# A change to a kernel

A Trainium2 kernel in Tile for eight cores. Each change is traced through the code before it is run; then its result is given, and at the end why.

## The inputs

From the reference program:

~~~python
kernel_name = 'mk_decoder_preln_d1_seqx_r4_c810b8'
~~~

The reference program's inputs, by name, type and shape, before any split over the cores:

~~~text
x: bfloat16 [4, 512, 512]
ctx_512: bfloat16 [4, 512, 128]
L0_attn_w_norm: bfloat16 [512]
L0_attn_W_in: bfloat16 [2576, 512]
L0_attn_w_conv: bfloat16 [1024, 1, 4]
L0_attn_dt_bias: bfloat16 [16]
L0_attn_A_log: bfloat16 [16]
L0_attn_W_h2i: bfloat16 [1024, 16]
L0_attn_W_out: bfloat16 [512, 1024]
L0_ffn_gate_w: bfloat16 [512, 16]
L0_ffn_expert_bias: bfloat16 [16]
L0_ffn_shared_gate_w: bfloat16 [512, 256]
L0_ffn_shared_up_w: bfloat16 [512, 256]
L0_ffn_shared_down_w: bfloat16 [256, 512]
L0_ffn_experts_gate_up: bfloat16 [16, 512, 512]
L0_ffn_experts_down: bfloat16 [16, 256, 512]
~~~

## The kernel

This version passes the check below. Parts that the changes do not touch are left out, as marked.

~~~python
import concourse.bass as bass
import concourse.tile as tile
from concourse import mybir
from concourse.dve_ops import TENSOR_MUL_SAT, TENSOR_SCALAR_MUL_SAT
from concourse.masks import make_identity
from concourse.replica_groups import get_cc_xor_peer_info
BF = mybir.dt.bfloat16
F32 = mybir.dt.float32
I32 = mybir.dt.int32
F16 = mybir.dt.float16
AF = mybir.ActivationFunctionType
OP = mybir.AluOpType
AX = mybir.AxisListType
GROUPS = [list(range(8))]
BIG = 3.0e38
LN_EPS = 1e-5
RMS_EPS = 1.1920929e-07
def input_shard_spec():
    return {
        "x": (("core_a", "core_b"), None, None),
        "ctx_512": (("core_a", "core_b"), None, None),
    }
def kernel(tc, ins, outs):
# ... lines 24 to 27 left out
    const = tc.alloc_tile_pool(name="const", bufs=1)
    def T(shape, dt, name):
        return const.tile(shape, dt, name=name)
    early = tc.alloc_tile_pool(name="early", bufs=1)
    def E(shape, dt, name):
        return early.tile(shape, dt, name=name)
# ... lines 34 to 80 left out
    gw = T([128, 4, 16], BF, "gw")
# ... lines 82 to 84 left out
    NE = 9
    GU = T([128, NE + 1, 4, 512], BF, "GU")
    DN = T([128, NE + 1, 2, 512], BF, "DN")
# ... lines 88 to 90 left out
    def load_experts(lo, hi):
        for e in range(lo, hi):
            nc.sync.dma_start(out=GU[:, e, :, :], in_=ins["L0_ffn_experts_gate_up"][e, :, :].rearrange("(k p) f -> p k f", p=128))
            nc.sync.dma_start(out=DN[:, e, :, :], in_=ins["L0_ffn_experts_down"][e, :, :].rearrange("(k p) d -> p k d", p=128))
# ... lines 95 to 97 left out
    identf = T([128, 128], F32, "identf")
    make_identity(nc, identf[:])
    ident = T([128, 128], BF, "ident")
# ... lines 101 to 110 left out
    ones = T([128, 128], BF, "ones")
    nc.vector.memset(ones[:], 1.0)
    ci = T([1, 40], I32, "ci")
    for i, v in ((32, 1), (33, 256), (34, 4), (35, 2), (36, 768), (37, 260)):
        nc.vector.memset(ci[:, i : i + 1], v)
    cmin = T([1, 32], F32, "cmin")
# ... lines 117 to 122 left out
    iot2 = T([128, 512], F16, "iot2")
    sgs = [T([128, 2, 260], BF, "sg%d" % i) for i in range(3)]
# ... lines 125 to 128 left out
    gwf = T([128, 4, 16], F32, "gwf")
# ... lines 130 to 175 left out
    KT = T([128, 4, 2, 512], BF, "KT")
    def evac(eng, out_ap, in_ap):
        if eng == "v":
            nc.vector.tensor_copy(out=out_ap, in_=in_ap)
        else:
            nc.scalar.copy(out=out_ap, in_=in_ap)
    ps1 = tc.alloc_tile_pool(name="ps1", bufs=1, space=bass.MemoryType.PSUM)
    def trp(shape, name="tr"):
        return ps1.tile(shape, BF, name=name, tag="tr", bufs=3)
    def mmp(shape, name="mm"):
        return ps1.tile(shape, F32, name=name, tag="mm", bufs=4)
# ... lines 187 to 221 left out
    pm = ps1.tile([128, 512], F32, name="pm", tag="pm", bufs=1)
    def xi(t):
        p = mmp([128, 512])
        for k in range(4):
            nc.tensor.matmul(p[:], lhsT=WxiT[:, k, t * 128 : (t + 1) * 128], rhs=xnT[:, k, :], start=(k == 0), stop=(k == 3))
        evac("v", xip[:, t, 4:516], p[:])
    def conv(t):
        pc = mmp([128, 512])
        for j in range(4):
            nc.tensor.matmul(pc[:], lhsT=diag[:, t * 4 + j, :], rhs=xip[:, t, 1 + j : 513 + j], start=(j == 0), stop=(j == 3))
        nc.scalar.activation(out=xs_i[:, t, :], in_=pc[:], func=AF.Silu)
    def mean(t):
        nc.tensor.matmul(pm[:], lhsT=selm[:, t, :, :].rearrange("p h n -> p (h n)"), rhs=xs_i[:, t, :], start=(t == 0), stop=(t == 3))
    def wz_T(q, eng):
        pt = trp([128, 4, 2, 128])
        for k in range(4):
            for r in range(2):
                nc.tensor.transpose(pt[:, k, r, :], Wz[:, 2 * q + r, k * 128 : (k + 1) * 128], ident[:])
        evac(eng, WzT[:, :, q * 256 : (q + 1) * 256].rearrange("p k (r c) -> p k r c", r=2), pt[:])
    zs = E([128, 8, 256], BF, "zs")
    def z_proj(q):
        p = mmp([128, 2, 256])
        for r in range(2):
            it = 2 * q + r
            for k in range(4):
                nc.tensor.matmul(
                    p[:, r, :], lhsT=WzT[:, k, it * 128 : (it + 1) * 128], rhs=xnT[:, k, bass.ds(s_pe * 256, 256)],
                    start=(k == 0), stop=(k == 3),
                )
        nc.scalar.activation(out=zs[:, 2 * q : 2 * q + 2, :], in_=p[:], func=AF.Silu)
    def wo_T(q, eng):
        pt = trp([128, 2, 4, 128])
        for r in range(2):
            it = 2 * q + r
            for t in range(4):
                nc.tensor.transpose(pt[:, r, t, :], Wo[:, t, it * 128 : (it + 1) * 128], ident[:])
        evac(eng, WoT[:, 2 * q : 2 * q + 2, :], pt[:].rearrange("p r t c -> p r (t c)"))
    def wh_T(hg, eng):
        pt = trp([8, 8, 128])
        for it in range(8):
            nc.tensor.transpose(pt[:, it, :], Wh[:, it, hg * 8 : (hg + 1) * 8], ident[:])
        evac(eng, WhT[:, hg, :], pt[:].rearrange("p t c -> p (t c)"))
# ... lines 264 to 279 left out
    nc.gpsimd.memset(ctxp[:, :, :, 16:32], 0.0)
    nc.gpsimd.memset(ctxp[:, :, :, 16:17], 1.0)
    nc.gpsimd.tensor_copy(out=ctxp[:, :, :, 0:16], in_=ctx[:].rearrange("p t (h d) -> p t h d", d=16))
    ksq = E([128, 4, 128], F32, "ksq")
    nc.gpsimd.tensor_tensor(out=ksq[:], in0=ctx[:], in1=ctx[:], op=OP.mult)
    x1 = T([128, 2, 512], F32, "x1")
    qp = T([128, 2, 2, 4, 4, 32], BF, "qp")
    V = T([128, 4, 8, 17], BF, "V")
    nc.gpsimd.tensor_copy(out=V[:], in_=ctxp[:, :, :, 0:17])
    nc.gpsimd.tensor_copy(out=gwf[:], in_=gw[:])
    nc.gpsimd.tensor_scalar(out=ebf[:], in0=ebias[:], scalar1=0.5, scalar2=None, op0=OP.add)
    nc.gpsimd.affine_select(
        out=tri[:], in_=ones[:], pattern=[[1, 128]], compare_op=OP.is_ge, fill=0.0, base=0, channel_multiplier=-1
    )
    nc.gpsimd.iota(iot1[:], pattern=[[1, 16]], base=0, channel_multiplier=0, allow_small_or_imprecise_dtypes=True)
    nc.gpsimd.iota(iot2[:], pattern=[[1, 512]], base=1, channel_multiplier=0, allow_small_or_imprecise_dtypes=True)
    for a in sgs:
        nc.gpsimd.memset(a[:], 0.0)
    onef = E([128, 128], F32, "onef")
    nc.gpsimd.memset(onef[:], 1.0)
# ... lines 300 to 328 left out
    py = mmp([8, 512])
# ... lines 330 to 383 left out
    def keys():
        pt = trp([128, 2, 4, 128])
        for j in range(2):
            for kt in range(4):
                nc.tensor.transpose(pt[:, j, kt, :], ctxp[:, kt, 4 * j : 4 * j + 4, :].rearrange("p h c -> p (h c)"), ident[:])
        for r in range(4):
            evac("a", KT[32 * r : 32 * r + 32, r, :, :], pt[32 * r : 32 * r + 32].rearrange("p j t c -> p j (t c)"))
# ... lines 391 to 394 left out
    def inv_std(rs, var, eps):
        nc.vector.tensor_scalar(out=rs, in0=var, scalar1=eps[0], scalar2=eps[1], op0=OP.mult, op1=OP.add)
        nc.gpsimd.tensor_tensor(out=rs, in0=rs, in1=nhalf[:, 0:1], op=OP.pow)
    def out_proj(t):
        po = mmp([128, 512])
        for it in range(8):
            nc.tensor.matmul(po[:], lhsT=gT[:, it, t * 128 : (t + 1) * 128], rhs=WoT[:, it, :], start=(it == 0), stop=(it == 7))
        nc.vector.tensor_tensor(out=x1[:, t, :], in0=po[:], in1=xres[:, t, :], op=OP.add)
    def queries(t):
        nc.vector.bn_stats(out=st1[:, t, :], in_=x1[:, t, :])
        nc.vector.bn_aggr(out=mv1[:, t, :], in_=st1[:, t, :])
        inv_std(rs1[:, t : t + 1], mv1[:, t, 1:2], (16.0, 16.0 * LN_EPS))
        for j in range(2):
            nc.vector.tensor_scalar(
                out=qp[:, t, j, :, :, 0:16].rearrange("p g r d -> p r g d"),
                in0=x1[:, t, j * 256 : (j + 1) * 256].rearrange("p (r g d) -> p r g d", r=4, g=4),
                scalar1=mv1[:, t, 0:1], scalar2=rs1[:, t : t + 1], op0=OP.subtract, op1=OP.mult,
            )
    def q_transposes(t, tp):
        for j in range(2):
            for g in range(4):
                nc.tensor.transpose(tp[:, j, g, :], qp[:, t, j, g, :, :].rearrange("p r c -> p (r c)"), ident[:])
        nc.vector.tensor_copy(out=qT[:, t, :, :, :], in_=tp[:])
# ... lines 418 to 425 left out
    on, k256, k4, k2, k768, k260 = nc.values_load_multi_w_load_instructions(
        ci[0:1, 32:38], engines=engs, min_val=1, max_val=768, skip_runtime_bounds_check_because="constants"
    )[1]
# ... lines 429 to 432 left out
    ps2 = tc.alloc_tile_pool(name="ps2", bufs=1, space=bass.MemoryType.PSUM, reuse_waits="tile")
    x2 = T([128, 2, 512], F32, "x2")
    pp = tc.alloc_tile_pool(name="pp", bufs=1, reuse_waits="tile")
    def L(shape, dt, name):
        return pp.tile(shape, dt, name=name)
    GU2 = L([128, 16 - NE, 4, 512], BF, "GU2")
    DN2 = L([128, 16 - NE, 2, 512], BF, "DN2")
    for e in range(NE, 16):
        nc.sync.dma_start(out=GU2[:, e - NE, :, :], in_=ins["L0_ffn_experts_gate_up"][e, :, :].rearrange("(k p) f -> p k f", p=128))
        nc.sync.dma_start(out=DN2[:, e - NE, :, :], in_=ins["L0_ffn_experts_down"][e, :, :].rearrange("(k p) d -> p k d", p=128))
    W = [(GU, DN, e) if e < NE else (GU2, DN2, e - NE) for e in range(16)]
    st2 = L([128, 2, 8, 6], F32, "st2")
    mv2 = L([128, 2, 2], F32, "mv2")
    rs2 = L([128, 2], F32, "rs2")
    rh2 = L([128, 2], F32, "rh2")
    x2T = L([128, 2, 4, 128], F32, "x2T")
    hb = L([128, 2, 4, 128], BF, "hb")
    hT = L([128, 4, 256], BF, "hT")
    sco = L([128, 2, 16], F32, "sco")
    cen = L([128, 2, 16], F32, "cen")
    lgt = L([128, 2, 16], F32, "lgt")
    bia = L([128, 2, 16], F32, "bia")
# ... lines 455 to 458 left out
    after = L([128, 2, 2, 16], F32, "after")
    sel = L([128, 2, 32], BF, "sel")
    comb = L([128, 2, 2, 16], F32, "comb")
    wsl = L([128, 2, 2], F32, "wsl")
    den = L([128, 2], F32, "den")
    def small(shape, name, dt=F32):
        return ps2.tile(shape, dt, name=name, tag="O", bufs=2)
    PTs, Os = {}, {}
    def scores(t, kv, gp):
        j, r = kv // 4, kv % 4
        S = ps2.tile([128, 4, 2, 128], F32, name="S", tag="S", bufs=3)
        for kt in range(4):
            nc.tensor.matmul(
                S[:, kt, :, :], lhsT=KT[:, r, j, kt * 128 : (kt + 1) * 128],
                rhs=qT[:, t, j, 2 * gp : 2 * gp + 2, :], start=True, stop=True,
            )
        PT = pp.tile([128, 4, 2, 128], BF, name="PT", tag="PT", bufs=3)
        nc.scalar.activation(out=PT[:], in_=S[:], func=AF.Exp)
        PTs[t, kv, gp] = PT
    def values(t, kv, gp):
        if gp == 0:
            Os[t, kv] = small([128, 4, 17], "O")
        O, PT = Os[t, kv], PTs.pop((t, kv, gp))
        for g in range(2):
            for kt in range(4):
                nc.tensor.matmul(
                    O[:, 2 * gp + g, :], lhsT=PT[:, kt, g, :], rhs=V[:, kt, kv, :], start=(kt == 0), stop=(kt == 3)
                )
        if gp == 0:
            return
        rd = pp.tile([128, 4, 1], F32, name="rd", tag="rd", bufs=2)
        nc.vector.reciprocal(out=rd[:], in_=O[:, :, 16:17])
        at = pp.tile([128, 4, 16], F32, name="at", tag="at", bufs=2)
        nc.vector.tensor_tensor(out=at[:], in0=O[:, :, 0:16], in1=rd[:].to_broadcast([128, 4, 16]), op=OP.mult)
        c = slice(kv * 64, (kv + 1) * 64)
        nc.vector.tensor_tensor(out=x2[:, t, c], in0=x1[:, t, c], in1=at[:].rearrange("p g d -> p (g d)"), op=OP.add)
        nc.vector.bn_stats(out=st2[:, t, kv, :], in_=x2[:, t, c])
        if kv % 2:
            k = kv // 2
            px = small([128, 144], "px")
            nc.tensor.transpose(px[:, 0:128], x2[:, t, k * 128 : (k + 1) * 128], identf[:])
            nc.vector.tensor_copy(out=x2T[:, t, k, :], in_=px[:, 0:128])
            pxs[t, k] = px
    pxs = {}
    def logits(t, k):
        plg = pxs.pop((t, k))[:, 128:144]
        nc.tensor.matmul(plg, lhsT=x2T[:, t, k, :], rhs=gwf[:, k, :], start=True, stop=True)
        if k == 0:
            nc.vector.tensor_copy(out=lgt[:, t, :], in_=plg)
        elif k < 3:
            nc.vector.tensor_tensor(out=lgt[:, t, :], in0=lgt[:, t, :], in1=plg, op=OP.add)
        return plg
    def route(t):
        nc.vector.bn_aggr(out=mv2[:, t, :], in_=st2[:, t, :, :].rearrange("p a b -> p (a b)"))
        inv_std(rs2[:, t : t + 1], mv2[:, t, 1:2], (1.0, LN_EPS))
        nc.gpsimd.tensor_scalar(out=rh2[:, t : t + 1], in0=rs2[:, t : t + 1], scalar1=-0.5, scalar2=None, op0=OP.mult)
        nc.vector.scalar_tensor_tensor(
            out=cen[:, t, :], in0=gcs[:], scalar=mv2[:, t, 0:1], in1=lgt[:, t, :], op0=OP.mult, op1=OP.subtract
        )
        plg = logits(t, 3)
        nc.vector.tensor_tensor(out=cen[:, t, :], in0=cen[:, t, :], in1=plg, op=OP.subtract)
        nc.scalar.activation(out=sco[:, t, :], in_=cen[:, t, :], func=AF.Tanh, scale=rh2[:, t : t + 1])
        nc.vector.scalar_tensor_tensor(
            out=bia[:, t, :], in0=sco[:, t, :], scalar=0.5, in1=ebf[:], op0=OP.mult, op1=OP.add
        )
        nc.vector.max(out=m8[:, t, :], in_=bia[:, t, :])
        nc.vector.max_index(out=i8[:, t, :], in_max=m8[:, t, :], in_values=bia[:, t, :])
        nc.vector.tensor_copy(out=i8f[:, t, 0:2], in_=i8[:, t, 0:2])
        nc.vector.tensor_tensor(
            out=oh[:, t, :, :], in0=iot1[:].unsqueeze(1).to_broadcast([128, 2, 16]),
            in1=i8f[:, t, 0:2].unsqueeze(2).to_broadcast([128, 2, 16]), op=OP.is_equal,
        )
        nc.vector.tensor_tensor(
            out=after[:, t, :, :], in0=iot1[:].unsqueeze(1).to_broadcast([128, 2, 16]),
            in1=i8f[:, t, 0:2].unsqueeze(2).to_broadcast([128, 2, 16]), op=OP.is_gt,
        )
        nc.vector.tensor_tensor(out=sel[:, t, 0:16], in0=oh[:, t, 0, :], in1=oh[:, t, 1, :], op=OP.add)
        nc.vector.tensor_tensor(out=sel[:, t, 16:32], in0=after[:, t, 0, :], in1=after[:, t, 1, :], op=OP.add)
    def hidden(t):
        nc.vector.tensor_scalar(
            out=hb[:, t, :, :], in0=x2[:, t, :].rearrange("p (k d) -> p k d", k=4), scalar1=mv2[:, t, 0:1],
            scalar2=rs2[:, t : t + 1], op0=OP.subtract, op1=OP.mult,
        )
        ph = small([128, 4, 128], "ph", BF)
        for k in range(4):
            nc.tensor.transpose(ph[:, k, :], hb[:, t, k, :], ident[:])
        if t:
            nc.scalar.copy(out=hT[:, :, t * 128 : (t + 1) * 128], in_=ph[:])
        else:
            nc.vector.tensor_copy(out=hT[:, :, t * 128 : (t + 1) * 128], in_=ph[:])
    def weights(t):
        nc.vector.tensor_scalar(out=sco[:, t, :], in0=sco[:, t, :], scalar1=0.5, scalar2=0.5, op0=OP.mult, op1=OP.add)
        nc.vector.tensor_tensor(
            out=comb[:, t, :, :], in0=oh[:, t, :, :], in1=sco[:, t, :].unsqueeze(1).to_broadcast([128, 2, 16]), op=OP.mult
        )
        nc.vector.tensor_reduce(out=wsl[:, t, :], in_=comb[:, t, :, :], axis=AX.X, op=OP.add)
        nc.vector.tensor_tensor(out=den[:, t : t + 1], in0=wsl[:, t, 0:1], in1=wsl[:, t, 1:2], op=OP.add)
        nc.vector.tensor_scalar(out=den[:, t : t + 1], in0=den[:, t : t + 1], scalar1=1e-20, scalar2=None, op0=OP.add)
        nc.vector.reciprocal(out=den[:, t : t + 1], in_=den[:, t : t + 1])
        nc.vector.tensor_scalar(out=wsl[:, t, :], in0=wsl[:, t, :], scalar1=den[:, t : t + 1], scalar2=None, op0=OP.mult)
    def guard(t):
        with tc.If(unsafe):
            for j in range(2):
                for g in range(4):
                    for r in range(4):
                        pS = ps2.tile([128, 512], F32, name="pS", tag="S", bufs=3)
                        nc.tensor.matmul(pS[:], lhsT=qT[:, t, j, g, :], rhs=KT[:, r, j, :], start=True, stop=True)
                        nc.vector.tensor_reduce(out=rmx[:, j, g, r : r + 1], in_=pS[:], axis=AX.X, op=OP.max)
            nc.vector.tensor_scalar(
                out=qp[:, t, :, :, :, 16].rearrange("p b c d -> p (b c) d"), in0=rmx[:].rearrange("p b c d -> p (b c) d"),
                scalar1=-1.0, scalar2=None, op0=OP.mult,
            )
            q_transposes(t, small([128, 2, 4, 128], "tq", BF))
    q_transposes(0, small([128, 2, 4, 128], "tq", BF))
    guard(0)
    queries(1)
    q_transposes(1, small([128, 2, 4, 128], "tq", BF))
    units = [(t, kv, gp) for t in range(2) for kv in range(8) for gp in range(2)]
    for i, unit in enumerate(units):
        scores(*unit)
        if i == 5:
            guard(1)
        if i:
            values(*units[i - 1])
        if i > 1:
            t, kv, gp = units[i - 2]
            if gp == 1 and kv % 2 and kv < 7:
                logits(t, kv // 2)
        if i >= 15:
            g, d, e = (W + [(GU, DN, NE)])[i - 15]
            nc.tensor.keepalive_nop([nc.tensor.lower_ap(g[:, e, 3, 508:512]), nc.tensor.lower_ap(d[:, e, 1, 508:512])])
        if i == 20:
            route(0)
            hidden(0)
            weights(0)
    values(*units[-1])
    route(1)
    hidden(1)
    ps2.release()
    ps3 = tc.alloc_tile_pool(name="ps3", bufs=1, space=bass.MemoryType.PSUM, reuse_waits="tile")
    def bank(tag, bufs, name, shape=(128, 4, 128), dt=F32):
        return ps3.tile(list(shape), dt, name=name, tag=tag, bufs=bufs)
    B = [ps3.tile([128, 2, 256], F32, name="B%d" % i, tag="B%d" % i, bufs=1) for i in range(6)]
    YY = ps3.tile([128, 4, 256], F32, name="YY", tag="YY", bufs=1)
    Bf = [b[:].rearrange("p a b -> p (a b)") for b in B]
    YYf = YY[:].rearrange("p a b -> p (a b)")
    xs2 = L([128, 4, 768], BF, "xs2")
    xg = [L([128, 4, 256], BF, "xg%d" % i) for i in range(3)]
    YT = L([128, 4, 768], BF, "YT")
    P = L([128, 2, 512], BF, "P")
    P1 = L([128, 2, 512], BF, "P1")
    PW = L([128, 2, 512], BF, "PW")
    PW1 = L([128, 2, 512], BF, "PW1")
    prod = L([128, 2, 2, 16], F32, "prod")
    pj = L([128, 2, 2], F32, "pj")
    Q = L([128, 2, 4, 128], BF, "Q")
    Yb = L([128, 4, 512], BF, "Yb")
    mine = L([128, 2, 512], BF, "mine")
    aS = L([128, 2, 256], BF, "aS")
    nc.gpsimd.memset(xs2[:, :, 512:514], 0.0)
    engs = [mybir.EngineType.PE, mybir.EngineType.DVE, mybir.EngineType.Activation]
    sp = [nc.tensor.shape_register(e) for e in range(16)]
    sa = [nc.scalar.shape_register(e) for e in range(32)]
    sv = [nc.vector.shape_register(e) for e in range(32)]
    aTs = [L([128, 2, 256], BF, "aT%d" % i) for i in range(3)]
    s_x, s_up, s_silu, s_mul, s_down, s_put, s_as, s_q, s_qe, s_yt, s_ye, s_yv, s_acc, s_mine = [
        tc.alloc_semaphore("s_" + n)
        for n in ("x", "up", "silu", "mul", "down", "put", "as", "q", "qe", "yt", "ye", "yv", "acc", "mine")
    ]
    def pattern(eng, regs, e, rows):
        eng.move_shape(regs, [[(on, cnt[e]), r, (on, on), (on, on)] for r in rows])
    def copy(out, in_):
        return nc.vector.custom_op(TENSOR_SCALAR_MUL_SAT, out=out, in0=in_, s0=1.0, s1=1.0, imm2=BIG)
    def fetch(e):
        r = sv[4 * (e % 4) : 4 * (e % 4) + 4]
        pattern(nc.vector, r, e, [(k768, k4), (k256, k4), (k260, k2), (k256, k2)])
        if e >= 3:
            nc.vector.wait_ge(s_up, e - 2)
        copy(xg[e % 3][:].shape_from_register(r[1]), xs2[:, :, bass.ds(off_v[e], 256)].shape_from_register(r[0])).then_inc(s_x, 1)
    def up(e):
        nc.tensor.wait_ge(s_x, e + 1)
        if e >= 3:
            nc.tensor.wait_ge(s_mul, e - 2)
        for m in range(4):
            for k in range(4):
                i = nc.tensor.matmul(
                    B[e % 3 * 2 + m // 2][:, m % 2, :].shape_from_register(sp[e]),
                    lhsT=W[e][0][:, W[e][2], k, m * 128 : (m + 1) * 128],
                    rhs=xg[e % 3][:, k, :].shape_from_register(sp[e]), start=(k == 0), stop=(k == 3),
                )
        i.then_inc(s_up, 1)
    def act(e):
        sg = sgs[e % 3][:, :, 0:256]
        pattern(nc.scalar, [sa[2 * e], sa[2 * e + 1]], e, [(k256, k2), (k260, k2)])
        nc.scalar.wait_ge(s_up, e + 1)
        nc.scalar.activation(
            out=sg.shape_from_register(sa[2 * e + 1]), in_=B[e % 3 * 2][:].shape_from_register(sa[2 * e]), func=AF.Silu
        ).then_inc(s_silu, 1)
    def mul(e):
        r = sv[4 * (e % 4) : 4 * (e % 4) + 4]
        nc.vector.wait_ge(s_silu, e + 1)
        if e >= 3:
            nc.vector.wait_ge(s_down, e - 2)
        nc.vector.custom_op(
            TENSOR_MUL_SAT, out=aTs[e % 3][:].shape_from_register(r[3]), in0=B[e % 3 * 2 + 1][:].shape_from_register(r[3]),
            in1=sgs[e % 3][:, :, 0:256].shape_from_register(r[2]), s0=BIG, s1=-BIG,
        ).then_inc(s_mul, 1)
    def halves(e):
        if e < 14:
            return [YY[:, m, :] for m in range(4)]
        return [B[2 * (e - 13) + m // 2][:, m % 2, :] for m in range(4)]
    def down(e):
        Y = halves(e)
        nc.tensor.wait_ge(s_mul, e + 1)
        if 0 < e < 14:
            nc.tensor.wait_ge(s_put, e)
        for m in range(4):
            for k in range(2):
                i = nc.tensor.matmul(
                    Y[m].shape_from_register(sp[e]), lhsT=W[e][1][:, W[e][2], k, m * 128 : (m + 1) * 128],
                    rhs=aTs[e % 3][:, k, :].shape_from_register(sp[e]), start=(k == 0), stop=(k == 1),
                )
        i.then_inc(s_down, 1)
    def place(e):
        r = sv[4 * (e % 4) : 4 * (e % 4) + 4]
        nc.vector.wait_ge(s_down, e + 1)
        if e < 14:
            copy(YT[:, :, bass.ds(off_v[e], 256)].shape_from_register(r[0]), YY[:].shape_from_register(r[1])).then_inc(s_put, 1)
            return
        if e == 14:
            for q in (14, 15):
                pattern(nc.vector, sv[16 + 2 * (q - 14) : 18 + 2 * (q - 14)], q, [(k768, k2), (k256, k2)])
        h = sv[16 + 2 * (e - 14) : 18 + 2 * (e - 14)]
        for a in range(2):
            i = copy(
                YT[:, 2 * a : 2 * a + 2, bass.ds(off_v[e], 256)].shape_from_register(h[0]),
                B[2 * (e - 13) + a][:].shape_from_register(h[1]),
            )
        i.then_inc(s_put, 1)
    with tc.manual_schedule(engines=set(engs)):
        pos = Bf[0][:, 0:32].rearrange("p (t e) -> p t e", t=2)
        cn = Bf[1][0:1, 0:32]
        for t in range(2):
            nc.tensor.matmul(cn, lhsT=ones[:, 0:1], rhs=sel[:, t, :], start=(t == 0), stop=(t == 1))
        for t in range(2):
            nc.tensor.matmul(pos[:, t, :], lhsT=tri[:], rhs=sel[:, t, 0:16], start=True, stop=False)
            if t:
                nc.tensor.matmul(pos[:, t, :], lhsT=ones[:], rhs=sel[:, 0, 0:16], start=False, stop=False)
            for t2 in range(2):
                nc.tensor.matmul(pos[:, t, :], lhsT=ones[:], rhs=sel[:, t2, 16:32], start=False, stop=(t2 == 1))
        nc.vector.tensor_tensor(out=ci[:, 0:32], in0=cn, in1=cmin[:], op=OP.max)
        nc.vector.tensor_tensor(out=prod[:], in0=oh[:], in1=pos.unsqueeze(2).to_broadcast([128, 2, 2, 16]), op=OP.mult)
        nc.vector.tensor_reduce(
            out=pj[:].rearrange("p t j -> p (t j)"), in_=prod[:].rearrange("p t j e -> p (t j) e"), axis=AX.X, op=OP.add
        )
        for t in range(2):
            nc.vector.tensor_scalar(out=P1[:, t, :], in0=iot2[:], scalar1=pj[:, t, 0:1], scalar2=None, op0=OP.is_equal)
            nc.vector.scalar_tensor_tensor(
                out=P[:, t, :], in0=iot2[:], scalar=pj[:, t, 1:2], in1=P1[:, t, :], op0=OP.is_equal, op1=OP.add
            )
        weights(1)
        for t in range(2):
            for j in range(2):
                nc.gpsimd.tensor_scalar(
                    out=(PW, PW1)[j][:, t, :], in0=iot2[:], scalar1=pj[:, t, j : j + 1], scalar2=wsl[:, t, j : j + 1],
                    op0=OP.is_equal, op1=OP.mult,
                )
            nc.gpsimd.tensor_tensor(out=PW[:, t, :], in0=PW[:, t, :], in1=PW1[:, t, :], op=OP.add)
        def shared(m):
            for k in range(4):
                nc.tensor.matmul(
                    YY[:, m, :], lhsT=GU[:, NE, k, m * 128 : (m + 1) * 128], rhs=hT[:, k, :], start=(k == 0), stop=(k == 3)
                )
        shared(0)
        shared(1)
        vals = nc.values_load_multi_w_load_instructions(
            ci[0:1, 0:32], engines=engs, min_val=0, max_val=512, skip_runtime_bounds_check_because="counts and offsets"
        )[1]
        cnt, off_v = vals[0:16], vals[16:32]
        for e in range(16):
            pattern(nc.tensor, [sp[e]], e, [(on, on)])
        sh = pp.tile([128, 2, 256], BF, name="sh", tag="sh", bufs=1)
        nc.scalar.activation(out=sh[:], in_=YY[:, 0:2, :], func=AF.Silu)
        shared(2)
        shared(3)
        for k in range(4):
            for t in range(2):
                nc.tensor.matmul(Bf[2 + k], lhsT=hb[:, t, k, :], rhs=P[:, t, :], start=(t == 0), stop=(t == 1))
            evac("va"[k % 2], xs2[:, k, 0:512], Bf[2 + k])
        done = {
            (s_as, 1): [],            (s_x, 16): [xs2], (s_up, 16): list(xg), (s_silu, 16): [], (s_mul, 16): list(sgs),
            (s_down, 16): aTs + [GU, DN, GU2, DN2], (s_put, 16): [YT], (s_q, 1): [PW], (s_qe, 1): [Q], (s_yt, 4): [],
            (s_ye, 2): [], (s_yv, 2): [Yb], (s_acc, 2): [], (s_mine, 2): B + [YY, mine, x2, aS, sh],
        }
        with tc.tile_critical(name="experts", done=done):
            for e in range(3):
                fetch(e)
            up(0)
            act(0)
            up(1)
            act(1)
            nc.vector.tensor_tensor(out=aS[:], in0=YY[:, 2:4, :], in1=sh[:], op=OP.mult).then_inc(s_as, 1)
            mul(0)
            mul(1)
            for e in range(16):
                if e + 2 < 16:
                    up(e + 2)
                if e == 0:
                    nc.tensor.wait_ge(s_as, 1)
                down(e)
                if e + 3 < 16:
                    fetch(e + 3)
                if e + 2 < 16:
                    act(e + 2)
                place(e)
                if e + 2 < 16:
                    mul(e + 2)
            qb = Bf[0].bitcast(BF).rearrange("p (t b s) -> p t b s", t=2, b=4)
            for t in range(2):
                for b in range(4):
                    i = nc.tensor.transpose(qb[:, t, b, :], PW[:, t, b * 128 : (b + 1) * 128], ident[:])
            i.then_inc(s_q, 1)
            nc.scalar.wait_ge(s_q, 1)
            nc.scalar.copy(out=Q[:], in_=qb).then_inc(s_qe, 1)
            nc.tensor.wait_ge(s_put, 14)
            acc = [YYf[:, t * 512 : t * 512 + 512] for t in range(2)]
            for t in range(2):
                for k in range(2):
                    nc.tensor.matmul(
                        acc[t], lhsT=aS[:, k, t * 128 : (t + 1) * 128], rhs=DN[:, NE, k, :], start=(k == 0), stop=False
                    )
            nc.tensor.wait_ge(s_put, 16)
            for b in range(4):
                yb = (Bf[1], Bf[2], Bf[3], Bf[4])[b].bitcast(BF).rearrange("p (k s) -> p k s", k=8)
                for k in range(4):
                    i = nc.tensor.transpose(yb[:, k, :], YT[:, k, b * 128 : (b + 1) * 128], ident[:])
                i.then_inc(s_yt, 1)
                eng = (nc.vector, nc.scalar)[b % 2]
                eng.wait_ge(s_yt, b + 1)
                ybf = yb[:, 0:4, :].rearrange("p k s -> p (k s)")
                if b % 2:
                    nc.scalar.copy(out=Yb[:, b, :], in_=ybf).then_inc(s_ye, 1)
                else:
                    nc.vector.tensor_copy(out=Yb[:, b, :], in_=ybf).then_inc(s_yv, 1)
            nc.tensor.wait_ge(s_qe, 1)
            for t in range(2):
                for b in range(4):
                    if not t:
                        nc.tensor.wait_ge((s_yv, s_ye)[b % 2], b // 2 + 1)
                    i = nc.tensor.matmul(acc[t], lhsT=Q[:, t, b, :], rhs=Yb[:, b, :], start=False, stop=(b == 3))
                i.then_inc(s_acc, 1)
                nc.vector.wait_ge(s_acc, t + 1)
                nc.vector.tensor_tensor(out=mine[:, t, :], in0=acc[t], in1=x2[:, t, :], op=OP.add).then_inc(s_mine, 1)
    every = L([128, 8, 1024], BF, "every")
    minef = mine[:].rearrange("p t d -> p (t d)")
    order = (1, 2, 4, 5, 6, 3, 7)
    with tc.collective(replica_groups=GROUPS, shared_outs=[every[:]], sems=7) as cc:
        for arm in tc.SwitchCoreId([mybir.EngineType.Pool]):
            me = arm.logical % 8
            if me:
# ... lines 819 to 822 left out
                )
            else:
                cc.wait_entry_barrier(synchronizes=[])
                for r in order:
                    back = get_cc_xor_peer_info(arm.logical + r, r, node_id_4=arm.node_id_4)
                    cc.wait_inc(cc.sems[r - 1], bin(back.peer_dma_mask).count("1"), acquire=[every[:, r, :]])
    of = out[:, :, :].rearrange("b s d -> (b s) d").rearrange("(r t p) d -> p r t d", r=8, t=2)
    with tc.If(pid_sp == 0):
        nc.sync.dma_start(out=of[:, 0, :, :], in_=mine[:])
        for r in order:
            nc.sync.dma_start(out=of[:, r, :, :], in_=every[:, r, :].rearrange("p (t d) -> p t d", t=2))
    ps3.release()
    pp.release()
    const.release()
~~~

## The check

Each version is built for the chip and then run in the instruction-level simulator with its race detector on. The run must end, and the outputs must be finite and agree with the reference within bounds. A version can fail by a data race, a semaphore race, a deadlock, NaN or inf, wrong values, a read of memory that it has not written, or a refusal by the build. The simulator fills memory that was never written with NaN and refuses most reads of bytes that still belong to an earlier tile. Tile gives a tile its slot at its first write; tiles of one tag take their slots in the order in which the code first writes them, while other ready work may be reordered; a deadlock over slots is found when the kernel is built. The race detector takes semaphore waits and drains, with what follows from them, as order. Queue order serves between TensorE's matmuls and transposes, except in the row-tile case below; on another engine it does not order a compute instruction's write after an earlier compute instruction's read, whatever the distance. It also counts as data races, when nothing orders them, two engines on one PSUM bank and 32-partition quadrant, reads included; two matmuls from different row tiles of one tiling mode into one bank and quadrant; and two Pool instructions in which different Q7 cores both read or both write the same 16 partitions, the cores being counted from each operand's start partition. A wait on an engine's compute instruction covers its earlier compute instructions. Most reads of SBUF or PSUM bytes last written under another tensor's name are refused, padding included.

## Change 1, to the kernel above

~~~diff
--- before.py
+++ after.py
@@ -286,7 +286,7 @@
     qp = T([128, 2, 2, 4, 4, 32], BF, "qp")
     V = T([128, 4, 8, 17], BF, "V")
     nc.gpsimd.tensor_copy(out=V[:], in_=ctxp[:, :, :, 0:17])
-    nc.gpsimd.tensor_copy(out=gwf[:], in_=gw[:])
+    nc.gpsimd.tensor_scalar(out=gwf[:], in0=gw[:], scalar1=0.5, scalar2=None, op0=OP.mult)
     nc.gpsimd.tensor_scalar(out=ebf[:], in0=ebias[:], scalar1=0.5, scalar2=None, op0=OP.add)
     nc.gpsimd.affine_select(
         out=tri[:], in_=ones[:], pattern=[[1, 128]], compare_op=OP.is_ge, fill=0.0, base=0, channel_multiplier=-1
@@ -444,7 +444,6 @@
     st2 = L([128, 2, 8, 6], F32, "st2")
     mv2 = L([128, 2, 2], F32, "mv2")
     rs2 = L([128, 2], F32, "rs2")
-    rh2 = L([128, 2], F32, "rh2")
     x2T = L([128, 2, 4, 128], F32, "x2T")
     hb = L([128, 2, 4, 128], BF, "hb")
     hT = L([128, 4, 256], BF, "hT")
@@ -477,8 +476,8 @@
         PTs[t, kv, gp] = PT
     def values(t, kv, gp):
         if gp == 0:
-            Os[t, kv] = small([128, 4, 17], "O")
-        O, PT = Os[t, kv], PTs.pop((t, kv, gp))
+            Os[t, kv] = small([128, 96], "O")
+        O, PT = Os[t, kv][:, 0:68].rearrange("p (g d) -> p g d", g=4), PTs.pop((t, kv, gp))
         for g in range(2):
             for kt in range(4):
                 nc.tensor.matmul(
@@ -493,31 +492,28 @@
         c = slice(kv * 64, (kv + 1) * 64)
         nc.vector.tensor_tensor(out=x2[:, t, c], in0=x1[:, t, c], in1=at[:].rearrange("p g d -> p (g d)"), op=OP.add)
         nc.vector.bn_stats(out=st2[:, t, kv, :], in_=x2[:, t, c])
-        if kv % 2:
-            k = kv // 2
-            px = small([128, 144], "px")
-            nc.tensor.transpose(px[:, 0:128], x2[:, t, k * 128 : (k + 1) * 128], identf[:])
-            nc.vector.tensor_copy(out=x2T[:, t, k, :], in_=px[:, 0:128])
-            pxs[t, k] = px
-    pxs = {}
-    def logits(t, k):
-        plg = pxs.pop((t, k))[:, 128:144]
+        if kv % 2 and (t, kv) != (1, 7):
+            flip(t, kv // 2, small([128, 128], "px"))
+    def flip(t, k, px):
+        nc.tensor.transpose(px[:], x2[:, t, k * 128 : (k + 1) * 128], identf[:])
+        nc.vector.tensor_copy(out=x2T[:, t, k, :], in_=px[:])
+    def logits(t, k, plg):
         nc.tensor.matmul(plg, lhsT=x2T[:, t, k, :], rhs=gwf[:, k, :], start=True, stop=True)
         if k == 0:
             nc.vector.tensor_copy(out=lgt[:, t, :], in_=plg)
         elif k < 3:
             nc.vector.tensor_tensor(out=lgt[:, t, :], in0=lgt[:, t, :], in1=plg, op=OP.add)
-        return plg
-    def route(t):
+        else:
+            nc.vector.tensor_tensor(out=cen[:, t, :], in0=plg, in1=cen[:, t, :], op=OP.subtract)
+    def stats(t):
         nc.vector.bn_aggr(out=mv2[:, t, :], in_=st2[:, t, :, :].rearrange("p a b -> p (a b)"))
         inv_std(rs2[:, t : t + 1], mv2[:, t, 1:2], (1.0, LN_EPS))
-        nc.gpsimd.tensor_scalar(out=rh2[:, t : t + 1], in0=rs2[:, t : t + 1], scalar1=-0.5, scalar2=None, op0=OP.mult)
         nc.vector.scalar_tensor_tensor(
             out=cen[:, t, :], in0=gcs[:], scalar=mv2[:, t, 0:1], in1=lgt[:, t, :], op0=OP.mult, op1=OP.subtract
         )
-        plg = logits(t, 3)
-        nc.vector.tensor_tensor(out=cen[:, t, :], in0=cen[:, t, :], in1=plg, op=OP.subtract)
-        nc.scalar.activation(out=sco[:, t, :], in_=cen[:, t, :], func=AF.Tanh, scale=rh2[:, t : t + 1])
+    def route(t, early=lambda: None):
+        nc.scalar.activation(out=sco[:, t, :], in_=cen[:, t, :], func=AF.Tanh, scale=rs2[:, t : t + 1])
+        early()
         nc.vector.scalar_tensor_tensor(
             out=bia[:, t, :], in0=sco[:, t, :], scalar=0.5, in1=ebf[:], op0=OP.mult, op1=OP.add
         )
@@ -534,18 +530,18 @@
         )
         nc.vector.tensor_tensor(out=sel[:, t, 0:16], in0=oh[:, t, 0, :], in1=oh[:, t, 1, :], op=OP.add)
         nc.vector.tensor_tensor(out=sel[:, t, 16:32], in0=after[:, t, 0, :], in1=after[:, t, 1, :], op=OP.add)
-    def hidden(t):
+    def normed(t):
         nc.vector.tensor_scalar(
             out=hb[:, t, :, :], in0=x2[:, t, :].rearrange("p (k d) -> p k d", k=4), scalar1=mv2[:, t, 0:1],
             scalar2=rs2[:, t : t + 1], op0=OP.subtract, op1=OP.mult,
         )
-        ph = small([128, 4, 128], "ph", BF)
+    def hidden(t, ph):
         for k in range(4):
             nc.tensor.transpose(ph[:, k, :], hb[:, t, k, :], ident[:])
         if t:
-            nc.scalar.copy(out=hT[:, :, t * 128 : (t + 1) * 128], in_=ph[:])
+            nc.scalar.copy(out=hT[:, :, t * 128 : (t + 1) * 128], in_=ph)
         else:
-            nc.vector.tensor_copy(out=hT[:, :, t * 128 : (t + 1) * 128], in_=ph[:])
+            nc.vector.tensor_copy(out=hT[:, :, t * 128 : (t + 1) * 128], in_=ph)
     def weights(t):
         nc.vector.tensor_scalar(out=sco[:, t, :], in0=sco[:, t, :], scalar1=0.5, scalar2=0.5, op0=OP.mult, op1=OP.add)
         nc.vector.tensor_tensor(
@@ -578,63 +574,60 @@
         scores(*unit)
         if i == 5:
             guard(1)
+        if i > 2:
+            t, kv, gp = units[i - 3]
+            if gp == 1 and kv % 2 and kv < 7:
+                logits(t, kv // 2, Os[t, kv + 1][:, 72:88])
         if i:
             values(*units[i - 1])
-        if i > 1:
-            t, kv, gp = units[i - 2]
-            if gp == 1 and kv % 2 and kv < 7:
-                logits(t, kv // 2)
-        if i >= 15:
-            g, d, e = (W + [(GU, DN, NE)])[i - 15]
-            nc.tensor.keepalive_nop([nc.tensor.lower_ap(g[:, e, 3, 508:512]), nc.tensor.lower_ap(d[:, e, 1, 508:512])])
         if i == 20:
+            stats(0)
+            logits(0, 3, small([128, 16], "plg")[:])
             route(0)
-            hidden(0)
+            normed(0)
+            hidden(0, small([128, 4, 128], "ph", BF)[:])
             weights(0)
     values(*units[-1])
-    route(1)
-    hidden(1)
     ps2.release()
     ps3 = tc.alloc_tile_pool(name="ps3", bufs=1, space=bass.MemoryType.PSUM, reuse_waits="tile")
-    def bank(tag, bufs, name, shape=(128, 4, 128), dt=F32):
-        return ps3.tile(list(shape), dt, name=name, tag=tag, bufs=bufs)
+    YY = ps3.tile([128, 4, 256], F32, name="YY", tag="YY", bufs=1)
     B = [ps3.tile([128, 2, 256], F32, name="B%d" % i, tag="B%d" % i, bufs=1) for i in range(6)]
-    YY = ps3.tile([128, 4, 256], F32, name="YY", tag="YY", bufs=1)
     Bf = [b[:].rearrange("p a b -> p (a b)") for b in B]
     YYf = YY[:].rearrange("p a b -> p (a b)")
     xs2 = L([128, 4, 768], BF, "xs2")
-    xg = [L([128, 4, 256], BF, "xg%d" % i) for i in range(3)]
+    xg = [L([128, 4, 256], BF, "xg%d" % i) for i in range(8)]
     YT = L([128, 4, 768], BF, "YT")
     P = L([128, 2, 512], BF, "P")
     P1 = L([128, 2, 512], BF, "P1")
     PW = L([128, 2, 512], BF, "PW")
-    PW1 = L([128, 2, 512], BF, "PW1")
     prod = L([128, 2, 2, 16], F32, "prod")
     pj = L([128, 2, 2], F32, "pj")
-    Q = L([128, 2, 4, 128], BF, "Q")
-    Yb = L([128, 4, 512], BF, "Yb")
-    mine = L([128, 2, 512], BF, "mine")
     aS = L([128, 2, 256], BF, "aS")
     nc.gpsimd.memset(xs2[:, :, 512:514], 0.0)
     engs = [mybir.EngineType.PE, mybir.EngineType.DVE, mybir.EngineType.Activation]
+    Q = xg[5][:].rearrange("p a b -> p (a b)").rearrange("p (t b s) -> p t b s", t=2, b=4)
+    Yb = [xg[b][:].rearrange("p a b -> p (a b)")[:, 0:512] for b in range(4)]
+    mine = xg[4][:].rearrange("p a b -> p (a b)").rearrange("p (t d) -> p t d", t=2)
     sp = [nc.tensor.shape_register(e) for e in range(16)]
     sa = [nc.scalar.shape_register(e) for e in range(32)]
     sv = [nc.vector.shape_register(e) for e in range(32)]
     aTs = [L([128, 2, 256], BF, "aT%d" % i) for i in range(3)]
-    s_x, s_up, s_silu, s_mul, s_down, s_put, s_as, s_q, s_qe, s_yt, s_ye, s_yv, s_acc, s_mine = [
+    s_x, s_up, s_silu, s_mul, s_down, s_put, s_q, s_qe, s_yt, s_ye, s_yv, s_acc, s_mine = [
         tc.alloc_semaphore("s_" + n)
-        for n in ("x", "up", "silu", "mul", "down", "put", "as", "q", "qe", "yt", "ye", "yv", "acc", "mine")
+        for n in ("x", "up", "silu", "mul", "down", "put", "q", "qe", "yt", "ye", "yv", "acc", "mine")
     ]
     def pattern(eng, regs, e, rows):
         eng.move_shape(regs, [[(on, cnt[e]), r, (on, on), (on, on)] for r in rows])
     def copy(out, in_):
         return nc.vector.custom_op(TENSOR_SCALAR_MUL_SAT, out=out, in0=in_, s0=1.0, s1=1.0, imm2=BIG)
     def fetch(e):
-        r = sv[4 * (e % 4) : 4 * (e % 4) + 4]
+        r = sv[4 * (e % 7) : 4 * (e % 7) + 4]
         pattern(nc.vector, r, e, [(k768, k4), (k256, k4), (k260, k2), (k256, k2)])
-        if e >= 3:
-            nc.vector.wait_ge(s_up, e - 2)
-        copy(xg[e % 3][:].shape_from_register(r[1]), xs2[:, :, bass.ds(off_v[e], 256)].shape_from_register(r[0])).then_inc(s_x, 1)
+        if e >= 8:
+            nc.vector.wait_ge(s_up, e - 7)
+        copy(xg[e % 8][:].shape_from_register(r[1]), xs2[:, :, bass.ds(off_v[e], 256)].shape_from_register(r[0])).then_inc(s_x, 1)
+    def up_bank(e):
+        return (4, 2, 0)[e % 3]
     def up(e):
         nc.tensor.wait_ge(s_x, e + 1)
         if e >= 3:
@@ -642,9 +635,9 @@
         for m in range(4):
             for k in range(4):
                 i = nc.tensor.matmul(
-                    B[e % 3 * 2 + m // 2][:, m % 2, :].shape_from_register(sp[e]),
+                    B[up_bank(e) + m // 2][:, m % 2, :].shape_from_register(sp[e]),
                     lhsT=W[e][0][:, W[e][2], k, m * 128 : (m + 1) * 128],
-                    rhs=xg[e % 3][:, k, :].shape_from_register(sp[e]), start=(k == 0), stop=(k == 3),
+                    rhs=xg[e % 8][:, k, :].shape_from_register(sp[e]), start=(k == 0), stop=(k == 3),
                 )
         i.then_inc(s_up, 1)
     def act(e):
@@ -652,21 +645,21 @@
         pattern(nc.scalar, [sa[2 * e], sa[2 * e + 1]], e, [(k256, k2), (k260, k2)])
         nc.scalar.wait_ge(s_up, e + 1)
         nc.scalar.activation(
-            out=sg.shape_from_register(sa[2 * e + 1]), in_=B[e % 3 * 2][:].shape_from_register(sa[2 * e]), func=AF.Silu
+            out=sg.shape_from_register(sa[2 * e + 1]), in_=B[up_bank(e)][:].shape_from_register(sa[2 * e]), func=AF.Silu
         ).then_inc(s_silu, 1)
     def mul(e):
-        r = sv[4 * (e % 4) : 4 * (e % 4) + 4]
+        r = sv[4 * (e % 7) : 4 * (e % 7) + 4]
         nc.vector.wait_ge(s_silu, e + 1)
         if e >= 3:
             nc.vector.wait_ge(s_down, e - 2)
         nc.vector.custom_op(
-            TENSOR_MUL_SAT, out=aTs[e % 3][:].shape_from_register(r[3]), in0=B[e % 3 * 2 + 1][:].shape_from_register(r[3]),
+            TENSOR_MUL_SAT, out=aTs[e % 3][:].shape_from_register(r[3]), in0=B[up_bank(e) + 1][:].shape_from_register(r[3]),
             in1=sgs[e % 3][:, :, 0:256].shape_from_register(r[2]), s0=BIG, s1=-BIG,
         ).then_inc(s_mul, 1)
     def halves(e):
         if e < 14:
             return [YY[:, m, :] for m in range(4)]
-        return [B[2 * (e - 13) + m // 2][:, m % 2, :] for m in range(4)]
+        return [B[up_bank(e - 1) + m // 2][:, m % 2, :] for m in range(4)]
     def down(e):
         Y = halves(e)
         nc.tensor.wait_ge(s_mul, e + 1)
@@ -680,116 +673,130 @@
                 )
         i.then_inc(s_down, 1)
     def place(e):
-        r = sv[4 * (e % 4) : 4 * (e % 4) + 4]
+        r = sv[4 * (e % 7) : 4 * (e % 7) + 4]
         nc.vector.wait_ge(s_down, e + 1)
         if e < 14:
             copy(YT[:, :, bass.ds(off_v[e], 256)].shape_from_register(r[0]), YY[:].shape_from_register(r[1])).then_inc(s_put, 1)
             return
         if e == 14:
             for q in (14, 15):
-                pattern(nc.vector, sv[16 + 2 * (q - 14) : 18 + 2 * (q - 14)], q, [(k768, k2), (k256, k2)])
-        h = sv[16 + 2 * (e - 14) : 18 + 2 * (e - 14)]
+                pattern(nc.vector, sv[28 + 2 * (q - 14) : 30 + 2 * (q - 14)], q, [(k768, k2), (k256, k2)])
+        h = sv[28 + 2 * (e - 14) : 30 + 2 * (e - 14)]
         for a in range(2):
             i = copy(
                 YT[:, 2 * a : 2 * a + 2, bass.ds(off_v[e], 256)].shape_from_register(h[0]),
-                B[2 * (e - 13) + a][:].shape_from_register(h[1]),
+                B[up_bank(e - 1) + a][:].shape_from_register(h[1]),
             )
         i.then_inc(s_put, 1)
+    sh = L([128, 2, 256], BF, "sh")
+    accS = x2T[:].rearrange("p t k c -> p t (k c)")
+    def shared(t, m):
+        for k in range(4):
+            nc.tensor.matmul(
+                YY[:, m, t * 128 : (t + 1) * 128], lhsT=GU[:, NE, k, m * 128 : (m + 1) * 128],
+                rhs=hT[:, k, t * 128 : (t + 1) * 128], start=(k == 0), stop=(k == 3),
+            )
     with tc.manual_schedule(engines=set(engs)):
+        stats(1)
+        flip(1, 3, B[0][:, 0, 0:128])
+        shared(0, 0)
+        shared(0, 1)
+        logits(1, 3, Bf[1][:, 0:16])
+        shared(0, 2)
+        shared(0, 3)
+        route(1, lambda: normed(1))
+        hidden(1, Bf[2][:, 0:256].bitcast(BF).rearrange("p (k c) -> p k c", k=4))
+        nc.scalar.activation(out=sh[:, 0, 0:1], in_=ident[:, 0:1], func=AF.Silu)
         pos = Bf[0][:, 0:32].rearrange("p (t e) -> p t e", t=2)
         cn = Bf[1][0:1, 0:32]
-        for t in range(2):
-            nc.tensor.matmul(cn, lhsT=ones[:, 0:1], rhs=sel[:, t, :], start=(t == 0), stop=(t == 1))
         for t in range(2):
             nc.tensor.matmul(pos[:, t, :], lhsT=tri[:], rhs=sel[:, t, 0:16], start=True, stop=False)
             if t:
                 nc.tensor.matmul(pos[:, t, :], lhsT=ones[:], rhs=sel[:, 0, 0:16], start=False, stop=False)
             for t2 in range(2):
                 nc.tensor.matmul(pos[:, t, :], lhsT=ones[:], rhs=sel[:, t2, 16:32], start=False, stop=(t2 == 1))
-        nc.vector.tensor_tensor(out=ci[:, 0:32], in0=cn, in1=cmin[:], op=OP.max)
+        for t in range(2):
+            nc.tensor.matmul(cn, lhsT=ones[:, 0:1], rhs=sel[:, t, :], start=(t == 0), stop=(t == 1))
+        for m in range(4):
+            shared(1, m)
+        nc.scalar.activation(out=sh[:], in_=YY[:, 0:2, :], func=AF.Silu)
         nc.vector.tensor_tensor(out=prod[:], in0=oh[:], in1=pos.unsqueeze(2).to_broadcast([128, 2, 2, 16]), op=OP.mult)
         nc.vector.tensor_reduce(
             out=pj[:].rearrange("p t j -> p (t j)"), in_=prod[:].rearrange("p t j e -> p (t j) e"), axis=AX.X, op=OP.add
         )
+        nc.vector.tensor_tensor(out=ci[:, 0:32], in0=cn, in1=cmin[:], op=OP.max)
         for t in range(2):
-            nc.vector.tensor_scalar(out=P1[:, t, :], in0=iot2[:], scalar1=pj[:, t, 0:1], scalar2=None, op0=OP.is_equal)
-            nc.vector.scalar_tensor_tensor(
-                out=P[:, t, :], in0=iot2[:], scalar=pj[:, t, 1:2], in1=P1[:, t, :], op0=OP.is_equal, op1=OP.add
-            )
+            for j in range(2):
+                nc.vector.tensor_scalar(
+                    out=(P, P1)[j][:, t, :], in0=iot2[:], scalar1=pj[:, t, j : j + 1], scalar2=None, op0=OP.is_equal
+                )
+            nc.vector.tensor_tensor(out=P[:, t, :], in0=P[:, t, :], in1=P1[:, t, :], op=OP.add)
+        nc.vector.tensor_tensor(out=aS[:], in0=YY[:, 2:4, :], in1=sh[:], op=OP.mult)
         weights(1)
         for t in range(2):
             for j in range(2):
                 nc.gpsimd.tensor_scalar(
-                    out=(PW, PW1)[j][:, t, :], in0=iot2[:], scalar1=pj[:, t, j : j + 1], scalar2=wsl[:, t, j : j + 1],
+                    out=(PW, P1)[j][:, t, :], in0=iot2[:], scalar1=pj[:, t, j : j + 1], scalar2=wsl[:, t, j : j + 1],
                     op0=OP.is_equal, op1=OP.mult,
                 )
-            nc.gpsimd.tensor_tensor(out=PW[:, t, :], in0=PW[:, t, :], in1=PW1[:, t, :], op=OP.add)
-        def shared(m):
-            for k in range(4):
-                nc.tensor.matmul(
-                    YY[:, m, :], lhsT=GU[:, NE, k, m * 128 : (m + 1) * 128], rhs=hT[:, k, :], start=(k == 0), stop=(k == 3)
-                )
-        shared(0)
-        shared(1)
+            nc.gpsimd.tensor_tensor(out=PW[:, t, :], in0=PW[:, t, :], in1=P1[:, t, :], op=OP.add)
         vals = nc.values_load_multi_w_load_instructions(
             ci[0:1, 0:32], engines=engs, min_val=0, max_val=512, skip_runtime_bounds_check_because="counts and offsets"
         )[1]
         cnt, off_v = vals[0:16], vals[16:32]
         for e in range(16):
             pattern(nc.tensor, [sp[e]], e, [(on, on)])
-        sh = pp.tile([128, 2, 256], BF, name="sh", tag="sh", bufs=1)
-        nc.scalar.activation(out=sh[:], in_=YY[:, 0:2, :], func=AF.Silu)
-        shared(2)
-        shared(3)
+        for t in range(2):
+            for k in range(4):
+                nc.tensor.matmul(Bf[2 + k], lhsT=hb[:, t, k, :], rhs=P[:, t, :], start=(t == 0), stop=(t == 1))
         for k in range(4):
-            for t in range(2):
-                nc.tensor.matmul(Bf[2 + k], lhsT=hb[:, t, k, :], rhs=P[:, t, :], start=(t == 0), stop=(t == 1))
             evac("va"[k % 2], xs2[:, k, 0:512], Bf[2 + k])
+        for t in range(2):
+            for k in range(2):
+                nc.tensor.matmul(
+                    Bf[t], lhsT=aS[:, k, t * 128 : (t + 1) * 128], rhs=DN[:, NE, k, :], start=(k == 0), stop=(k == 1)
+                )
+            nc.scalar.copy(out=accS[:, t, :], in_=Bf[t])
+            nc.gpsimd.tensor_tensor(out=x2[:, t, :], in0=x2[:, t, :], in1=accS[:, t, :], op=OP.add)
         done = {
-            (s_as, 1): [],            (s_x, 16): [xs2], (s_up, 16): list(xg), (s_silu, 16): [], (s_mul, 16): list(sgs),
-            (s_down, 16): aTs + [GU, DN, GU2, DN2], (s_put, 16): [YT], (s_q, 1): [PW], (s_qe, 1): [Q], (s_yt, 4): [],
-            (s_ye, 2): [], (s_yv, 2): [Yb], (s_acc, 2): [], (s_mine, 2): B + [YY, mine, x2, aS, sh],
+            (s_x, 16): [xs2], (s_up, 16): [], (s_silu, 16): [], (s_mul, 16): list(sgs),
+            (s_down, 16): aTs + [GU, DN, GU2, DN2], (s_put, 16): [YT], (s_q, 1): [PW, ident], (s_qe, 1): [], (s_yt, 4): [],
+            (s_ye, 2): [], (s_yv, 2): [], (s_acc, 2): [], (s_mine, 2): B + [YY, x2] + xg,
         }
         with tc.tile_critical(name="experts", done=done):
+            nc.tensor.keepalive_nop([nc.tensor.lower_ap(w[:]) for w in (GU, DN, GU2, DN2)])
             for e in range(3):
                 fetch(e)
             up(0)
             act(0)
             up(1)
             act(1)
-            nc.vector.tensor_tensor(out=aS[:], in0=YY[:, 2:4, :], in1=sh[:], op=OP.mult).then_inc(s_as, 1)
             mul(0)
+            fetch(3)
             mul(1)
             for e in range(16):
                 if e + 2 < 16:
                     up(e + 2)
-                if e == 0:
-                    nc.tensor.wait_ge(s_as, 1)
                 down(e)
-                if e + 3 < 16:
-                    fetch(e + 3)
+                if e + 4 < 16:
+                    fetch(e + 4)
                 if e + 2 < 16:
                     act(e + 2)
                 place(e)
                 if e + 2 < 16:
                     mul(e + 2)
-            qb = Bf[0].bitcast(BF).rearrange("p (t b s) -> p t b s", t=2, b=4)
+            qb = Bf[4].bitcast(BF).rearrange("p (t b s) -> p t b s", t=2, b=4)
             for t in range(2):
                 for b in range(4):
                     i = nc.tensor.transpose(qb[:, t, b, :], PW[:, t, b * 128 : (b + 1) * 128], ident[:])
             i.then_inc(s_q, 1)
             nc.scalar.wait_ge(s_q, 1)
-            nc.scalar.copy(out=Q[:], in_=qb).then_inc(s_qe, 1)
+            nc.scalar.copy(out=Q, in_=qb).then_inc(s_qe, 1)
             nc.tensor.wait_ge(s_put, 14)
             acc = [YYf[:, t * 512 : t * 512 + 512] for t in range(2)]
-            for t in range(2):
-                for k in range(2):
-                    nc.tensor.matmul(
-                        acc[t], lhsT=aS[:, k, t * 128 : (t + 1) * 128], rhs=DN[:, NE, k, :], start=(k == 0), stop=False
-                    )
             nc.tensor.wait_ge(s_put, 16)
             for b in range(4):
-                yb = (Bf[1], Bf[2], Bf[3], Bf[4])[b].bitcast(BF).rearrange("p (k s) -> p k s", k=8)
+                yb = (Bf[5], Bf[2], Bf[3], Bf[0])[b].bitcast(BF).rearrange("p (k s) -> p k s", k=8)
                 for k in range(4):
                     i = nc.tensor.transpose(yb[:, k, :], YT[:, k, b * 128 : (b + 1) * 128], ident[:])
                 i.then_inc(s_yt, 1)
@@ -797,20 +804,20 @@
                 eng.wait_ge(s_yt, b + 1)
                 ybf = yb[:, 0:4, :].rearrange("p k s -> p (k s)")
                 if b % 2:
-                    nc.scalar.copy(out=Yb[:, b, :], in_=ybf).then_inc(s_ye, 1)
+                    nc.scalar.copy(out=Yb[b], in_=ybf).then_inc(s_ye, 1)
                 else:
-                    nc.vector.tensor_copy(out=Yb[:, b, :], in_=ybf).then_inc(s_yv, 1)
+                    nc.vector.tensor_copy(out=Yb[b], in_=ybf).then_inc(s_yv, 1)
             nc.tensor.wait_ge(s_qe, 1)
             for t in range(2):
                 for b in range(4):
                     if not t:
                         nc.tensor.wait_ge((s_yv, s_ye)[b % 2], b // 2 + 1)
-                    i = nc.tensor.matmul(acc[t], lhsT=Q[:, t, b, :], rhs=Yb[:, b, :], start=False, stop=(b == 3))
+                    i = nc.tensor.matmul(acc[t], lhsT=Q[:, t, b, :], rhs=Yb[b], start=(b == 0), stop=(b == 3))
                 i.then_inc(s_acc, 1)
                 nc.vector.wait_ge(s_acc, t + 1)
                 nc.vector.tensor_tensor(out=mine[:, t, :], in0=acc[t], in1=x2[:, t, :], op=OP.add).then_inc(s_mine, 1)
     every = L([128, 8, 1024], BF, "every")
-    minef = mine[:].rearrange("p t d -> p (t d)")
+    minef = mine.rearrange("p t d -> p (t d)")
     order = (1, 2, 4, 5, 6, 3, 7)
     with tc.collective(replica_groups=GROUPS, shared_outs=[every[:]], sems=7) as cc:
         for arm in tc.SwitchCoreId([mybir.EngineType.Pool]):
@@ -828,7 +835,7 @@
                     cc.wait_inc(cc.sems[r - 1], bin(back.peer_dma_mask).count("1"), acquire=[every[:, r, :]])
     of = out[:, :, :].rearrange("b s d -> (b s) d").rearrange("(r t p) d -> p r t d", r=8, t=2)
     with tc.If(pid_sp == 0):
-        nc.sync.dma_start(out=of[:, 0, :, :], in_=mine[:])
+        nc.sync.dma_start(out=of[:, 0, :, :], in_=mine)
         for r in order:
             nc.sync.dma_start(out=of[:, r, :, :], in_=every[:, r, :].rearrange("p (t d) -> p t d", t=2))
     ps3.release()
~~~

### Trace

1. Hunks in order.
   - `gwf` is now half of `gw`, on Pool. `rh2` goes.
   - `O` becomes `small([128, 96], "O")` with a 68-column view. `px` shrinks to 128 columns. `flip`, `logits(t, k, plg)`, `stats`, `route`, `normed` and `hidden(t, ph)` are split out.
   - Unit loop: `logits` runs one unit later into `Os[t, kv + 1][:, 72:88]`. The in-loop keepalives go, and tile 1's last part moves to the manual section.
   - `ps3`: `YY` comes first. There are eight `xg`; `Q`, `Yb`, `mine` become views of `xg[5]`, `xg[0..3]`, `xg[4]`. `PW1` and `s_as` go.
   - `fetch` uses `e % 8` and registers `e % 7`. `up_bank` is (4, 2, 0). The halves use `sv[28:32]`.
   - Manual section: `stats(1)`, `flip`, split `shared(t, m)`, `aS`, and the shared down projection into `Bf[t]`, copied to `accS` (a view of `x2T`) and added into `x2` on Pool.
   - Critical section: one keepalive, fetch distance 4, new banks for `qb` and `yb`, `acc` starting at `b == 0`.

2. Router sign and scale. Before: cen = gcs·mean − lgt − plg and sco = tanh(−0.5·rs·cen). Now lgt and plg are halved and `in0=plg, in1=cen, op=OP.subtract` gives plg/2 + lgt/2 − gcs·mean, used with scale `rs2`. This matches only if `gcs` is halved too. The lines that form `gcs` are left out. A float32 `onef` sits beside the float32 `gwf`, which fits a column sum taken from `gwf`, and then it halves by itself. That stays a small open risk. Halving and sign are exact in fp32.

3. `Os[t, kv + 1]` at the time of use. i=6: units[3]=(0,1,1), so `logits(0, 0, Os[0, 2][:, 72:88])`. `Os[0, 2]` was made at i=5 by values(units[4])=(0,2,0). i=22: units[19]=(1,1,1) uses `Os[1, 2]`, made at i=21. Last, i=30: units[27]=(1,5,1) uses `Os[1, 6]`, made at i=29. `kv < 7` excludes kv=7.
   Does `start=True` here spoil `O`? The gp=0 groups are closed at kt=3. The Trainium skill's PSUM page says the first matmul clears the bank's bits, not its data, and gp=1 opens new groups after it. Columns 0:68 and 72:88 are disjoint. DVE's read of plg against PE's next write in that bank is one tile's dependency, which Tile orders. Closed.

4. Tag "O", two slots: can an allocation wait on a later use? Around i=20 the order is O(1,1), px, plg, ph, then O(1,2) at i=21. plg needs O(1,1), whose last read precedes it in `values`. ph needs px, copied in `flip`. O(1,2) needs plg, read in `logits`. Every release precedes the claim two places on. No cycle. `stats(0)` needs lgt with k=0..2; k=2 ran at i=14 (units[11]=(0,5,1)).

5. `values(*units[-1])` skips the flip for (1,7), and `flip(1, 3, B[0][:, 0, 0:128])` does it later, before `logits(1, 3, Bf[1][:, 0:16])`. PSUM: `YY` 2 banks plus six `B`, 8 banks in all.

6. Manual order. PE: flip, shared(0,0..1), logits, shared(0,2..3), four transposes, pos, cn, shared(1,·), xs2 products, down products. DVE: stats, x2T copy, cen, normed, routing, prod, pj, ci, P, aS, weights, evac (k=0 and 2). ACT: Tanh, hT copy, dummy Silu, sh, evac, accS. Each input comes from an earlier line, so no wait points forward.
   Is all of `YY` written when `sh` and `aS` read it? t=0 fills columns 0:128 of each m and t=1 fills 128:256, m=0..3. Later starts clear bits only. Yes.
   `ph` is `Bf[2][:, 0:256].bitcast(BF)`, 512 bf16, 4×128. It is read by ACT before the xs2 product restarts B2. The four xs2 groups interleave in four different banks.

7. `P1` is read by DVE in `P += P1`, then rewritten by Pool. That is a tracked write after read outside the critical section. `accS` overwrites `x2T` after `logits(1, 3)` read it, by the same tile's history. The Pool add touches only SBUF, starting at partition 0. `Bf[0]` and `Bf[1]` held pos and cn; DVE read both before the down products, again tracked.

8. Rings in the critical section. `fetch(8)` rewrites xg[0] after `wait_ge(s_up, 1)`; up(0) read it. `fetch(15)` waits for 8; up(7) read xg[7]. up(3) waits for `s_x` 4, raised by fetch(3), which precedes mul(1). In loop e=0 DVE runs fetch(4), place(0), mul(2); PE's down(1) waits for s_mul 2 and s_put 1, both supplied without a later PE step. At e=11 fetch(15) is the last. No deadlock.
   Registers: groups e..e+4 are live, distinct modulo 7, indices 0..27. The halves use 28..31, and 32 exist.

9. Banks. up(e) waits for s_mul e−2, so act and mul of e−3 have left its pair. `sgs` and `aTs` keep their chains. down(14) uses up_bank(13)=2, B2/B3, after s_mul 15; act(15) and mul(15) use B4/B5. down(15) uses up_bank(14)=0, B0/B1, after s_mul 16. qb in B4 follows down(15), which waited for s_mul 16 and thereby act(15). yb in B5, B2, B3, B0 follows `wait_ge(s_put, 16)`, which closes the reads by place(14) and place(15). `acc` reuses YY after s_put 14. With the shared term moved out, `start=(b == 0)` is the right opening.

10. Does removing `s_as` leave down(0) writing YY under the read for `aS`? `aS` is now formed before the critical section, so it is one of its tracked predecessors. x2's Pool writes are likewise. The shared term enters once, through x2.

11. Aliases of `xg`. `Q` (1024 elements of xg[5]): fetch(13) wrote it, up(13) read it. ACT waits for s_q, raised by a PE transpose after up(15), and PE's wait on s_x covers the DVE write. `Yb[0]` goes to xg[0] after s_yt 1, on the same chain past up(8). `mine` in xg[4] is written after s_acc, past up(12). All reads use bytes just written in full under the same tensor's name. `done` moves xg to (s_mine, 2), so the collective waits for mine.

12. `(s_q, 1): [PW, ident]` gives up `ident` while the YT transposes still read it. Does anything write those bytes afterwards? `ident` is in `const`, released last, and `every` comes from `pp`. No writer exists.

13. The keepalive reads all of GU, DN, GU2, DN2: rows 0..8 by expert, row 9 the shared expert, seven rows each in the second pair. Rows 0..15 and NE are all used by matmuls, so they are loaded. Four operands on one nop, where there were two, is builder behaviour the Trainium skill does not state.

14. Space per partition: xg adds 5×2048 = 10240 bytes. PW1, Q, Yb, mine give back 2048+2048+4096+2048 = 10240. rh2 goes and sh keeps its size. No growth.

15. No fault found. The riskiest new accesses are the views of `xg`, closed by the s_q, s_yt and s_acc waits behind up(15). What remains is the unseen `gcs` line and the wider keepalive. The forecast is a pass.

Verdict before the run: it passes the check (chance of passing: 86 in 100).

### Result

The version passed the check.

## Why change 1 passed

A near version read memory that it had not written, or went out of bounds:

~~~text
concourse.bass_interp.WorkerFailure: Worker process crashed during simulation: 1 (exit code 1), 2 (exit code 1), 3 (exit code 1), 4 (exit code 1), 5 (exit code 1), 6 (exit code 1), 7 (exit code 1), 8 (exit code 1)
Worker 1 raised RuntimeError: Attempt to read data for psum tensor YY_1656 (id: 170) accessed memory that's potentially conflicting with
- tr_646 (line 184, id: 42)
(The other workers' errors are in this exception's `raised`, and on stderr.)
~~~

From that version to this one:

~~~diff
--- before.py
+++ after.py
@@ -718,4 +718,7 @@
         for t in range(2):
             nc.tensor.matmul(cn, lhsT=ones[:, 0:1], rhs=sel[:, t, :], start=(t == 0), stop=(t == 1))
+        for m in range(4):
+            shared(1, m)
+        nc.scalar.activation(out=sh[:], in_=YY[:, 0:2, :], func=AF.Silu)
         nc.vector.tensor_tensor(out=prod[:], in0=oh[:], in1=pos.unsqueeze(2).to_broadcast([128, 2, 2, 16]), op=OP.mult)
         nc.vector.tensor_reduce(
@@ -738,7 +741,4 @@
                 )
             nc.gpsimd.tensor_tensor(out=PW[:, t, :], in0=PW[:, t, :], in1=P1[:, t, :], op=OP.add)
-        for m in range(4):
-            shared(1, m)
-        nc.scalar.activation(out=sh[:], in_=YY[:, 0:2, :], func=AF.Silu)
         vals = nc.values_load_multi_w_load_instructions(
             ci[0:1, 0:32], engines=engs, min_val=0, max_val=512, skip_runtime_bounds_check_because="counts and offsets"
~~~

The place that could most easily have broken is `YY`, which is now filled in two halves: `shared(0, m)` writes columns 0:128 of each m, and `shared(1, m)` writes columns 128:256. `aS` is formed by a DVE read of `YY[:, 2:4, :]` and of `sh`, which ACT forms from `YY[:, 0:2, :]`, so all eight calls must stand before it in the manual order.

Here `for m in range(4): shared(1, m)` and the Silu into `sh` stand right after the `cn` matmuls, ahead of the `aS` multiply.

The near version had those three lines only after the Pool work on `PW`. The printed code has the `aS` multiply ahead of that Pool work, and the diff leaves that line where it is, so in the near version DVE read `YY[:, 2:4, :]` while columns 128:256 of each m were unwritten under that name and still held bytes of an earlier PSUM tile. The message says this: a read of `YY_1656` conflicts with `tr_646`, a transpose tile of `ps1`. It names neither the instruction nor the columns, but the `aS` multiply is the only read of `YY` that the moved lines put ahead of its fill: the Silu moved together with the matmuls and stayed behind them.

The rule comes from the check and the message: most reads of bytes last written under another tensor's name are refused. The `xg` views and the rings hold by their semaphore chains, as the run confirms for the simulator.

On a chip. No chip run of this version is shown, and a pass in the simulator leaves that open.

The trace in hindsight. Step 6 decided it: it asked whether "all of `YY`" is written when `sh` and `aS` read it, and closed it on both column halves, which is what the near version broke.

Step 8, "PE's down(1) waits for s_mul 2 and s_put 1, both supplied without a later PE step", holds: place(0) raises `s_put` to 1 after `s_down` 1, from down(0), an earlier PE step. 

Recounted: register groups 0 to 27 plus 28 to 31; 10240 bytes added and 10240 returned; `up_bank` pairs for down(14) and down(15).

Steps 2 and 13 rested on left-out lines (`gcs`) and unstated builder behaviour (four operands on the keepalive); the pass settles both for the check.

To carry over. When a change splits the fill of a PSUM tile into parts and moves its readers in a manually ordered section, check that every part's matmuls stand before the first read of the whole range.
